# A change to a kernel

A Trainium2 kernel in Tile. Each change is traced through the code before it is run; then its result is given, and at the end why.

## The inputs

From the reference program:

~~~python
kernel_name = 'mk_macaron_d1_jaxref_r4_f99b67'
~~~

The reference program's inputs, by name, type and shape:

~~~text
L0_attn_x: float32 [4, 1024, 512]
L0_attn_Wq: float32 [512, 512]
L0_attn_bq: float32 [512]
L0_attn_Wk: float32 [128, 512]
L0_attn_bk: float32 [128]
L0_attn_Wv: float32 [128, 512]
L0_attn_bv: float32 [128]
L0_attn_Wo: float32 [512, 512]
L0_attn_bo: float32 [512]
L0_ffn_w_gate_up: float32 [4096, 512]
L0_ffn_w_proj: float32 [512, 2048]
~~~

## The kernel

This version passes the check below. Parts that the changes do not touch are left out, as marked.

~~~python
from contextlib import ExitStack
import numpy as np
import concourse.bass as bass
import concourse.tile as tile
from concourse import mybir
from concourse._compat import with_exitstack
from concourse.masks import make_identity
F32 = mybir.dt.float32
BF16 = mybir.dt.bfloat16
F32R = mybir.dt.float32r
AF = mybir.ActivationFunctionType
ALU = mybir.AluOpType
AX = mybir.AxisListType
PSUM = bass.MemoryType.PSUM
DRAM = bass.MemoryType.DRAM
P = 128
D = 512
H = 2048
HQ, HKV, HD = 32, 8, 16
G = HQ // HKV
SLOT = 32
W = 256
GROUP = 64
# ... lines 24 to 26 left out
DC = D // P
HC = H // P
@with_exitstack
def tile_macaron_block(
    ctx: ExitStack,
    tc: tile.TileContext,
    x: bass.AP,
    wq: bass.AP,
    bq: bass.AP,
    wk: bass.AP,
    bk: bass.AP,
    wv: bass.AP,
    bv: bass.AP,
    wo: bass.AP,
    bo: bass.AP,
    w_gate_up: bass.AP,
    w_proj: bass.AP,
# ... lines 44 to 46 left out
):
    nc = tc.nc
    B, T, _ = x.shape
    NT = T // P
    NB = T // 512
    KV = HKV * HD
    const = ctx.enter_context(tc.tile_pool(name="const", bufs=1))
    xpool = ctx.enter_context(tc.tile_pool(name="xpool", bufs=2 * NT))
    small = ctx.enter_context(tc.tile_pool(name="small", bufs=4))
    ident = const.tile([P, P], F32, name="ident")
    make_identity(nc, ident)
    ident16 = const.tile([P, P], BF16, name="ident16")
    nc.vector.tensor_copy(ident16, ident)
    ones = const.tile([P, 1], F32, name="ones")
    nc.gpsimd.memset(ones, 1.0)
    mhalf = const.tile([P, 4], F32, name="mhalf")
    nc.gpsimd.memset(mhalf, -0.5)
    dram = ctx.enter_context(tc.tile_pool(name="dram", bufs=1, space=DRAM))
# ... lines 65 to 150 stand in the diff
        n = len(tiles)
        mv = small.tile([P, n, 2], F32, tag="mv", name=f"mv_{label}")
        for i, t in enumerate(tiles):
            st = small.tile([P, 6], F32, tag="st", name=f"st_{label}_{i}")
            nc.vector.bn_stats(st, t)
            nc.vector.bn_aggr(mv[:, i, :], st)
        var = small.tile([P, n], F32, tag="var", name=f"var_{label}")
        nc.vector.tensor_scalar(var, mv[:, :, 1], LN_EPS, None, ALU.add)
        rstd = small.tile([P, n], F32, tag="rstd", name=f"rstd_{label}")
        inverse_root(rstd, var, n)
        for i, t in enumerate(tiles):
            xn = pool.tile([P, D], F32, tag=tag, name=f"xn_{label}_{i}", bufs=bufs)
            nc.vector.tensor_scalar(
                xn, t, mv[:, i, 0:1], rstd[:, i : i + 1], ALU.subtract, ALU.mult
            )
            yield xn
    def turned(xn, label, ps, tag, dst, low=None):
        pt = ps.tile([P, DC, P], F32, tag=tag, name=f"pxn_{label}")
        for c in range(DC):
            nc.tensor.transpose(pt[:, c, :], xn[:, c * P : (c + 1) * P], ident)
        nc.scalar.copy(dst, pt)
        if low is not None:
# ... lines 173 to 190 stand in the diff
        def normalize(self, k, some, rows, ps, tag):
            if k not in self.inputs:
                pool = self.wp if k % 2 else self.even
                self.inputs[k] = [
                    pool.tile([P, DC, 512], F32R, tag=n, name=f"{n}_{self.label}_{k}", bufs=1)
                    for n in ("xT", "xL")
                ]
            xT, xL = self.inputs[k]
            label = f"{self.label}_{k}_{some[0]}"
            for i, xn in zip(some, normal_rows(self.tiles(k, some), label, rows, "xn")):
# ... lines 201 to 210 stand in the diff
                            pg,
                            lhsT=self.weights[k, hc][:, c, part, :],
                            rhs=xp[:, c, :],
                            start=(c == 0 and n == 0),
# ... lines 215 to 224 stand in the diff
                self.accs[k] = [acc]
            else:
                acc = self.accs[k][0]
                sq = wp.tile([P, 512], F32, tag="sq", name=f"sq_{label}", bufs=1)
                nc.gpsimd.tensor_tensor(sq, h, h, ALU.mult)
                if (k, hc) == self.order[-1]:
# ... lines 231 to 239 stand in the diff
        def project(self, k, hc, parts, some):
            if hc == 0 and 0 in some:
                self.pos[k] = [
                    self.ps.tile([P, D], F32, tag="po", name=f"po_{self.label}_{k}_{i}")
                    for i in range(4)
                ]
            for i in some:
                for n, h in enumerate(parts):
                    nc.tensor.matmul(
                        self.pos[k][i],
                        lhsT=h[:, i * P : (i + 1) * P],
                        rhs=w_pT[hc],
                        start=(hc == 0 and n == 0),
                        stop=(hc == HC - 1 and n == 1),
                    )
        def factors(self, k):
            label = f"{self.label}_{k}"
            pq = self.ps.tile([P, 4], F32, tag="gu", name=f"pq_{label}")
            for i in range(4):
                for n, acc in enumerate(self.accs[k]):
                    nc.tensor.matmul(
                        pq[:, i : i + 1],
                        lhsT=acc[:, i * P : (i + 1) * P],
                        rhs=ones,
                        start=(n == 0),
                        stop=(n == len(self.accs[k]) - 1),
                    )
            ms = small.tile([P, 4], F32, tag="ms", name=f"ms_{label}")
            nc.vector.tensor_scalar(ms, pq, 1.0 / H, RMS_EPS, ALU.mult, ALU.add)
            inv = small.tile([P, 4], F32, tag="inv", name=f"inv_{label}")
            inverse_root(inv, ms, 4)
            half = small.tile([P, 4], F32, tag="half", name=f"half_{label}")
            nc.vector.tensor_scalar(half, inv, 0.5, None, ALU.mult)
            return half
        def end(self, k, half):
            b, tb, which = self.blocks[k]
            for i, t in enumerate(self.tiles(k)):
                nc.vector.scalar_tensor_tensor(
                    t, self.pos[k][i], half[:, i : i + 1], t, ALU.mult, ALU.add
                )
                if which == "z":
                    at = (tb * 4 + i) * P
                    nc.sync.dma_start(out[b, at : at + P, :], t)
                    if b + 2 < B:
                        self.later.append((2 + i, lambda i=i: load_x(b + 2, tb * 4 + i)))
        def run(self):
            with tc.tile_pool(name=f"f{self.label}", bufs=2, reuse_waits="tile") as wp, tc.tile_pool(
# ... lines 287 to 319 stand in the diff
                    self.project(*behind, [0, 1])
                share(n, 4)
                if behind is not None:
                    self.project(*behind, [2, 3])
                    if behind[1] == HC - 1:
                        self.end(behind[0], self.factors(behind[0]))
                rest()
                if short:
                    share(n, 2)
                if k + 1 < len(self.blocks) and 4 <= hc < 12 and hc % 2 == 0:
                    for turn in self.normalize(k + 1, [hc // 2 - 2], self.wp, self.ps, "gu"):
                        self.later.append((hc + 1, turn))
                for step in [step for step in self.later if step[0] == hc]:
                    self.later.remove(step)
                    step[1]()
            for i in range(4):
                for behind in due:
                    self.project(*behind, [i])
                if i == 1:
                    half = self.factors(k)
            self.end(k, half)
            if self.beside is not None:
# ... lines 342 to 347 stand in the diff
            self.issued, self.allowed, self.over, self.at = 0, 0, set(), {}
        def load(self, upto=None):
            if upto is not None:
                self.allowed = max(self.allowed, self.order.index(upto) + 1)
            while self.issued < self.allowed:
                n = self.issued
                if n >= 4 and self.order[n - 4] not in self.over:
                    return
                key = self.order[n]
                name = "_".join(map(str, key))
                tiles = [
                    self.pool.tile([P, T], F32R, tag=t, name=f"{t}_{name}") for t in ("p0", "p1", "p2")
                ]
                self.at[key] = tiles
                self.issued += 1
                LOADERS[key[0]](key, tiles)
        def done(self, key):
            self.over.add(key)
            self.load()
    def load_heads(key, tiles):
        _, b, g = key
        q, k = at[b].d_q, at[b].d_k
        nc.sync.dma_start(
            tiles[0].bitcast(F32), q[g * G * HD : (g + 1) * G * HD].rearrange("m r t -> (m r) t")
        )
        for part in range(2):
            nc.sync.dma_start(
                tiles[1 + part].bitcast(F32),
                k[part, g * HD : (g + 1) * HD]
                .rearrange("d r t -> (d r) t")
                .unsqueeze(0)
                .to_broadcast([G, 2 * HD, T]),
            )
    def load_weights(n):
        def load(key, tiles):
            for i in range(n[0], n[1]):
                nc.sync.dma_start(
                    tiles[i - n[0]].bitcast(F32), d_w[i].rearrange("p c k -> p (c k)")
                )
            if n[0] == 3 and key[1] < B:
                t = tiles[2].bitcast(F32)
                for src, at, m in ((bq, 0, D), (bk, D, KV), (bv, D + KV, KV)):
                    nc.sync.dma_start(t[:, at : at + m], src.partition_broadcast(P))
                for src, at in ((cos, D + 2 * KV), (sin, D + 2 * KV + NT * HD)):
                    nc.sync.dma_start(t[:, at : at + NT * HD], src.rearrange("p i d -> p (i d)"))
        return load
# ... lines 394 to 400 left out
    }
    def attention_input_output(new, old, then):
        n_in = B if new is None else new.b
        with tc.tile_pool(name=f"ai{n_in}", bufs=1, reuse_waits="tile") as wp, tc.tile_pool(
            name=f"aip{n_in}", bufs=1, space=PSUM, reuse_waits="tile"
        ) as ps:
            put = old.project_out(wp, ps, 2 if new is not None else 6) if old is not None else None
            def follow(i):
                if i == 0:
                    for n in range(then.AHEAD):
# ... lines 411 to 416 stand in the diff
                while old.after:
                    old.after.pop(0)()
                for i in range(NT):
                    put(i, range(DC - 1, DC) if i < 6 else range(DC))
                    if 2 <= i < 6:
                        follow(i - 2)
            else:
                steps = new.project_in(wp, ps)
                for n, step in enumerate(steps):
                    step()
                    if put is not None:
                        if 1 <= n < 3:
                            old.after.pop(0)()
                        for i in {3: (0, 1), 4: (2, 3), 8: (4,)}.get(n, ()):
                            put(i, range(DC))
# ... lines 432 to 434 left out
                places.load(("m", n_in, 0))
                if put is not None:
                    for i in range(5, NT):
                        put(i, range(DC))
            for kind in ("out", "t1", "t2"):
                if new is not None or kind == "out":
                    places.done((kind, n_in))
    class Attention:
        STEPS = NB * NT
        ITEMS = NT * 2
        FIRST = 3
        EARLY = (FIRST * ITEMS + 4) * G
        def __init__(self, b):
            self.b = b
            self.d_q = dram.tile([D, 2, T], F32, tag="d_q", name=f"d_q_{b}", bufs=2)
            self.d_k = dram.tile([2, KV, 2, T], F32, tag="d_k", name=f"d_k_{b}", bufs=2)
            self.d_o = dram.tile([HQ, 2, HD, T], F32, tag="d_o", name=f"d_o_{b}", bufs=2)
            self.aT, self.after, self.when = {}, [], 0
            self.counts, self.turns = [0] * G, [0] * HKV
            self.pm, self.mT, self.mrows = {}, {}, {}
            self.early_rows = None
            self.turning = []
        def project_in(self, wp, ps):
# ... lines 458 to 460 left out
            b_qkv = aux[:, : D + 2 * KV]
            cos_sb, sin_sb = (
                aux[:, at : at + NT * HD].rearrange("p (i d) -> p i d", d=HD)
                for at in (D + 2 * KV, D + 2 * KV + NT * HD)
# ... lines 465 to 468 left out
            def normalize(i):
                xTs[i] = wp.tile([P, DC, P], F32, tag="axT", name=f"axT_{b}_{i}", bufs=2)
                rows = self.early_rows if i == 0 else None
                if rows is None:
                    (rows,) = normal_rows([xt[b, i]], f"a_{b}_{i}", wp, "xn")
                turned(rows, f"a_{b}_{i}", ps, "pt", xTs[i])
            def project(i):
# ... lines 476 to 508 left out
            def turn(i):
                qr = rotated.pop(i)
                at = slice(i * P, (i + 1) * P)
                pt = ps.tile([P, DC, P], F32, tag="pqT", name=f"pqT_{b}_{i}")
                pk = ps.tile([P, P], F32, tag="pkT", name=f"pkT_{b}_{i}")
                for c in range(DC):
                    nc.tensor.transpose(pt[:, c, :], qr[:, c * P : (c + 1) * P], ident)
                nc.tensor.transpose(pk, qr[:, D:], ident)
                high = wp.tile([P, DC + 1, P], F32R, tag="high", name=f"qh_{b}_{i}")
                low = wp.tile([P, DC + 1, P], F32R, tag="low", name=f"ql_{b}_{i}")
                for n, src in ((slice(0, DC), pt), (DC, pk)):
                    nc.scalar.copy(high[:, n], src)
                    nc.vector.tensor_tensor(low[:, n], src, high[:, n].bitcast(F32), ALU.subtract)
                for part, t in enumerate((high, low)):
                    nc.sync.dma_start(
                        self.d_q[:, part, at].rearrange("(c p) t -> p c t", p=P),
                        t[:, :DC, :].bitcast(F32),
                    )
                    for r in range(2):
                        nc.sync.dma_start(self.d_k[part, :, r, at], t[:, DC, :].bitcast(F32))
# ... lines 529 to 536 left out
        def divide(self, c, wp):
            b, at = self.b, slice(c * 8, (c + 1) * 8)
            n = 8 * T // P
            narrow = wp.tile([P, n], F32, tag="den", name=f"den_{b}_{c}", bufs=2)
# ... lines 541 to 579 left out
        def maxima(self, j, ps, bufs, passes):
# ... lines 581 to 584 left out
            if g not in self.pm:
                self.pm[g] = ring.tile([P, NT, G, 2], F32, tag="pm", name=f"pm_{self.b}_{g}")
            pm = self.pm[g]
            tag = "sm" if bufs < 4 else "gu"
            s = ps.tile([P, 512], F32, tag=tag, name=f"sm_{self.b}_{g}_{j}_{n}", bufs=bufs)
            at = slice(j * SLOT, (j + 1) * SLOT)
            def step(part):
                if part < 2:
                    nc.tensor.matmul(
                        s,
                        lhsT=q[at, i * P : (i + 1) * P],
                        rhs=k[part][at, half * 512 : (half + 1) * 512],
                        start=(part == 0),
                        stop=(part == 1),
                    )
            def end():
                nc.vector.tensor_reduce(pm[:, i, j, half : half + 1], s, AX.X, ALU.max)
                self.turns[g] += 1
                if self.turns[g] == G * self.ITEMS:
                    self.subtract_maxima(g, ps, bufs)
                    places.done(("m", self.b, g))
            passes.append(step)
            return end
        def subtract_maxima(self, g, ps, bufs):
            b = self.b
            m = small.tile([P, NT, G], F32, tag="m", name=f"m_{b}_{g}")
            nc.vector.tensor_reduce(m, self.pm[g], AX.X, ALU.max, negate=True)
            mst = small.tile([P, G, 2, NT], F32, tag="mst", name=f"mst_{b}_{g}")
            by_head = m.rearrange("p i j -> p j i")
            nc.vector.tensor_copy(mst[:, :, 0, :].bitcast(F32R), by_head)
            nc.vector.tensor_tensor(
                mst[:, :, 1, :].bitcast(F32R), by_head, mst[:, :, 0, :], ALU.subtract
            )
            rows = G * 2 * NT
            tag = "sm" if bufs < 4 else "gu"
            def turn():
                pt = ps.tile([P, 512], F32, tag=tag, name=f"pmT_{b}_{g}", bufs=bufs)
                nc.tensor.transpose(pt[:rows, :P], mst.rearrange("p j r i -> p (j r i)"), ident)
                mrow = small.tile([rows, P], F32R, tag="mrow", name=f"mrow_{b}_{g}", bufs=2)
                nc.vector.tensor_copy(mrow, pt[:rows, :P])
                self.mT[g] = dram.tile([rows, P], F32, tag="d_m", name=f"d_m_{b}_{g}", bufs=HKV)
                nc.sync.dma_start(self.mT[g], mrow.bitcast(F32))
                if g == 0:
                    self.maxima_in(g, ring, 1)
            self.turning.append(turn)
        def maxima_in(self, g, wp, bufs):
            t = wp.tile([P, T], F32R, tag="mT", name=f"mT_{self.b}_{g}", bufs=bufs)
            flat = self.mT[g].rearrange("(j r i) t -> j r (i t)", j=G, r=2)
            for j in range(G):
                nc.sync.dma_start(t[j * SLOT : j * SLOT + 2, :].bitcast(F32), flat[j])
# ... lines 635 to 641 stand in the diff
                (0.8, "s", 1),
            ):
                if share >= at:
                    places.load((kind, self.b, g))
            if n == 4 and self.turning:
                self.turning.pop(0)()
            if share < 0:
                return
            if sum(self.counts) + n <= min(share, 1.0) * self.EARLY:
                passes, ends = [], []
                for e in range(n):
                    ends.append(self.maxima(sum(self.counts) % G, ps, 4, passes))
                together(passes, ends)
        def heads(self, keep):
            b = self.b
            with tc.tile_pool(name=f"ac{b}", bufs=2, reuse_waits="tile") as wp, tc.tile_pool(
                name=f"acp{b}", bufs=1, space=PSUM, reuse_waits="tile"
            ) as ps, tc.manual_schedule():
                self.run(keep, wp, ps)
        def run(self, keep, wp, ps):
            b = self.b
            o = None
            def scores(g, qh, kc, pair, passes):
                name = f"{b}_{g}_{qh}_{kc}_{pair}"
                s = ps.tile([P, 2, 512], F32, tag="s", name=f"s_{name}", bufs=2)
                keys, queries = slice(kc * P, (kc + 1) * P), slice(qh * 512, (qh + 1) * 512)
                q, *k = places.at["s", b, g]
                def step(part):
                    for e in range(2):
                        r = (2 * pair + e) * SLOT
                        at = slice(r, r + (SLOT if part < 2 else 2))
                        nc.tensor.matmul(
                            s[:, e, :],
                            lhsT=k[part][at, keys] if part < 2 else ones_r[at, :],
                            rhs=(q if part < 2 else self.mrows[g])[at, queries],
                            start=(part == 0),
                            stop=(part == 2),
                        )
                w = wp.tile([P, 2, 512], F32, tag="e", name=f"e_{name}", bufs=4)
                def end():
                    nc.scalar.activation(w, s, AF.Exp, scale=1.0 / HD**0.5)
                passes.append(step)
                return w, end
            def weigh(g, qh, kc, es):
# ... lines 686 to 696 left out
                if kc == NT - 1:
# ... lines 698 to 705 left out
                    if qh == NB - 1 and g % 2 == 1:
# ... lines 707 to 710 left out
            places.load(("t2", b + 1) if b + 1 < B else ("out", B))
            for n in range(HKV * self.STEPS):
                g, qh, kc = n // self.STEPS, n // NT % NB, n % NT
                if n % self.STEPS == 4 and g > 0:
                    places.done(("s", b, g - 1))
                if n % self.STEPS > 0 and g + 1 < HKV and g + 1 in self.mT and g + 1 not in self.mrows:
                    self.maxima_in(g + 1, wp, 2)
                if self.after and n in (self.when + 7, self.when + 12):
                    self.after.pop(0)()
                if n == HKV * self.STEPS - 8 and b + 1 < B:
# ... lines 721 to 723 left out
                turn = self.turning.pop(0) if self.turning else None
                first, *sides = pattern[n % 4]
                es = {}
                for pair, heads in zip((first, 1 - first), sides):
                    passes, beside = [], []
                    es[pair], end = scores(g, qh, kc, pair, passes)
                    ends = [end]
                    for j in heads:
                        if n > 0 and self.counts[j] < HKV * self.ITEMS:
                            ends.append(self.maxima(j, ps, 3, beside))
                    together(passes, ends, beside, late=pair != first)
                if late is not None:
                    weigh(*late)
                if turn is not None:
                    turn()
                late = g, qh, kc, es
            weigh(*late)
            places.done(("s", b, HKV - 2))
            places.done(("s", b, HKV - 1))
    def together(passes, ends, beside=(), late=False):
        for part in range(3):
            for step in passes:
                step(part)
            for step in beside:
                if part >= late:
# ... lines 749 to 765 stand in the diff
        places.order += [(kind, b) for kind in ("in", "out", "t1", "t2")]
        places.order += [("m", b, 0), ("m", b, 1), ("m", b, 2), ("s", b, 0)]
        for g in range(Attention.FIRST, HKV):
            places.order += [("m", b, g), ("s", b, g - Attention.FIRST + 1)]
        places.order += [("s", b, g) for g in range(HKV - Attention.FIRST + 1, HKV)]
    places.order.append(("out", B))
    def stage(b):
# ... lines 773 to 779 stand in the diff
    for b in range(B):
        then.run()
        with tc.tile_pool(name=f"out{b}", bufs=1, side="right", reuse_waits="tile") as keep:
            at[b].heads(keep)
            then = stage(b + 1)
            attention_input_output(at[b + 1] if b + 1 < B else None, at[b], then)
    then.run()
def rope_tables(t):
    f = np.float32
    inv = f(1.0) / f(ROPE_BASE) ** (np.arange(0, HD, 2, dtype=f) / f(HD))
    ang = np.arange(t, dtype=f)[:, None] * inv[None, :].astype(f)
    c, s = np.cos(ang), np.sin(ang)
    tables = np.concatenate([c, c], 1), np.concatenate([-s, s], 1)
    return [
        np.ascontiguousarray(a.astype(f).reshape(t // P, P, HD).transpose(1, 0, 2)) for a in tables
# ... lines 795 to 808 left out
def kernel(**inputs):
    import concourse.bacc as bacc
    from concourse.bass_utils import run_bass_kernel_spmd as run
    nc = bacc.Bacc("TRN2", target_bir_lowering=False, num_devices=1)
    arrays = {f"in_{n}_dram": np.ascontiguousarray(inputs[n]) for n in _INS}
# ... lines 814 to 822 left out
    r = run(nc, [arrays], core_ids=[0])
    return r.results[0]["out_0_dram"]
~~~

## The check

Each version is built for the chip and then run in the instruction-level simulator with its race detector on. The run must end, and the outputs must be finite and agree with the reference within bounds. A version can fail by a data race, a semaphore race, a deadlock, NaN or inf, wrong values, a read of memory that it has not written, or a refusal by the build. The simulator fills memory that was never written with NaN and refuses most reads of bytes that still belong to an earlier tile. Tile gives a tile its slot at its first write; tiles of one tag take their slots in the order in which the code first writes them, while other ready work may be reordered; a deadlock over slots is found when the kernel is built.

## Change 1, to the kernel above

~~~diff
--- before.py
+++ after.py
@@ -65,86 +65,20 @@
     d_w = dram.tile([5, P, DC, W], F32, name="d_w")
     ones_r = const.tile([P, P], F32R, name="ones_r")
     nc.vector.tensor_copy(ones_r, ones.to_broadcast([P, P]))
-    d_guT = dram.tile([HC, P, DC * 2 * P], F32, name="d_guT")
+    d_guT = dram.tile([HC, P, DC * 2 * P], BF16, name="d_guT")
     w_pT = [const.tile([P, D], F32R, name=f"w_pT{c}") for c in range(HC)]
-    streamed = ctx.enter_context(tc.tile_pool(name="streamed", bufs=4))
-    vs = const.tile([P, NT, HKV, SLOT], F32, name="vs")
-    nc.gpsimd.memset(vs[:, :, :, HD:], 1.0)
+    streamed = ctx.enter_context(tc.tile_pool(name="streamed", bufs=3))
     xt = {}
     def load_x(b, i):
         t = xpool.tile([P, D], F32, tag="x", name=f"x_{b}_{i}")
         nc.sync.dma_start(t, x[b, i * P : (i + 1) * P, :])
         xt[b, i] = t
-    def gate_up_tile(name):
-        return streamed.tile([P, DC, 2, P], F32R, tag="guT", name=name)
-    def gate_up(label, hc):
-        t = gate_up_tile(f"guT_{label}_{hc}")
-        nc.sync.dma_start(t.rearrange("p c g k -> p (c g k)").bitcast(F32), d_guT[hc])
-        return t
-    def ternary_weights(hc, wp, ps):
-        w = wp.tile([P, 12, P], F32, tag="w", name=f"w_{hc}")
-        r = slice(hc * P, (hc + 1) * P)
-        ru = slice(H + hc * P, H + (hc + 1) * P)
-        nc.sync.dma_start(w[:, 0:4, :], w_gate_up[r, :].rearrange("p (c k) -> p c k", k=P))
-        nc.sync.dma_start(w[:, 4:8, :], w_gate_up[ru, :].rearrange("p (c k) -> p c k", k=P))
-        nc.sync.dma_start(w[:, 8:12, :], w_proj[:, r].rearrange("(c p) k -> p c k", p=P))
-        n = 12 * P
-        ng = n // GROUP
-        def sixteen(name, bufs=1):
-            return wp.tile([P, n], BF16, tag=name, name=f"{name}_{hc}", bufs=bufs)
-        wb = sixteen("wb", 2)
-        nc.scalar.copy(wb, w.rearrange("p c k -> p (c k)"))
-        mean = small.tile([P, ng], F32, tag="wmean", name=f"wmean_{hc}")
-        nc.vector.tensor_reduce(
-            mean, wb.rearrange("p (a k) -> p a k", k=GROUP), AX.X, ALU.add, apply_absolute_value=True
-        )
-        scale = small.tile([P, ng], BF16, tag="wscale", name=f"wscale_{hc}")
-        nc.vector.tensor_scalar(scale, mean, 1.0 / GROUP, 1e-8, ALU.mult, ALU.max)
-        wide = sixteen("wide")
-        nc.scalar.copy(
-            wide.rearrange("p (a k) -> p a k", k=GROUP),
-            scale.unsqueeze(2).to_broadcast([P, ng, GROUP]),
-        )
-        bits = mybir.dt.uint16
-        double = sixteen("double")
-        nc.vector.tensor_scalar(double.bitcast(bits), wb.bitcast(bits), 0x7FFF, None, ALU.bitwise_and)
-        nc.vector.tensor_scalar(double, double, 2.0, None, ALU.mult)
-        mask = double
-        nc.vector.tensor_tensor(mask, double, wide, ALU.is_gt)
-        q = sixteen("wq", 2)
-        nc.vector.tensor_scalar(q.bitcast(bits), wb.bitcast(bits), 0x8000, None, ALU.bitwise_and)
-        nc.vector.tensor_tensor(q.bitcast(bits), q.bitcast(bits), wide.bitcast(bits), ALU.bitwise_or)
-        nc.vector.tensor_tensor(q, q, wb, ALU.subtract)
-        nc.vector.tensor_tensor(q, q, wb, ALU.add)
-        nc.vector.tensor_tensor(q, q, mask, ALU.mult)
-        w_guT = gate_up_tile(f"guT_{hc}")
-        for part in range(3):
-            pt = ps.tile([P, DC, P], BF16, tag="gu", name=f"pw_{hc}_{part}")
-            for c in range(DC):
-                at = (part * DC + c) * P
-                nc.tensor.transpose(pt[:, c, :], q[:, at : at + P], ident16)
-            if part < 2:
-                nc.scalar.copy(w_guT[:, :, part, :], pt)
-            else:
-                nc.scalar.copy(w_pT[hc].rearrange("p (c k) -> p c k", k=P), pt)
-        nc.sync.dma_start(d_guT[hc], w_guT.rearrange("p c g k -> p (c g k)").bitcast(F32))
-        return w_guT
-    def attention_weights(n, wp, ps):
-        src, at, r = [
-            *[(wq, 0, r) for r in range(DC)],
-            (wk, D, 0),
-            (wv, D + KV, 0),
-            *[(wo, D + 2 * KV, r) for r in range(DC)],
-        ][n]
-        w = wp.tile([P, D], F32, tag="wa", name=f"wa_{n}")
-        nc.sync.dma_start(w, src[r * P : (r + 1) * P, :])
-        pt = ps.tile([P, DC, P], F32, tag="gu", name=f"pwa_{n}")
-        for c in range(DC):
-            nc.tensor.transpose(pt[:, c, :], w[:, c * P : (c + 1) * P], ident)
-        wT = wp.tile([P, DC, P], F32, tag="waT", name=f"waT_{n}")
-        nc.scalar.copy(wT, pt)
-        i, at = divmod(at + r * P, W)
-        nc.sync.dma_start(d_w[i, :, :, at : at + P], wT)
+    def narrow_tile(name):
+        return streamed.tile([P, DC, 2, P], BF16, tag="g16", name=name)
+    def widened(t, name):
+        w = streamed.tile([P, DC, 2, P], F32R, tag="guT", name=name)
+        nc.scalar.copy(w, t)
+        return w
     def inverse_root(dst, src, n):
         nc.gpsimd.tensor_tensor(dst, src, mhalf[:, :n], ALU.pow)
     def normal_rows(tiles, label, pool, tag, bufs=1):
@@ -173,18 +107,25 @@
             nc.vector.tensor_tensor(low, pt, dst.bitcast(F32), ALU.subtract)
     class FeedForward:
         AHEAD = 3
-        def __init__(self, blocks, label, prepare=None, beside=None):
-            self.blocks, self.label, self.prepare, self.beside = blocks, label, prepare, beside
-            self.lag = 1 if prepare is not None else 2
+        LAG = 2
+        UNITS = (("h", 2),)
+        def __init__(self, blocks, label, beside=None, begin=0):
+            self.blocks, self.label, self.beside, self.begin = blocks, label, beside, begin
             self.order = [(k, hc) for k in range(len(blocks)) for hc in range(HC)]
             self.inputs, self.pos, self.accs, self.weights = {}, {}, {}, {}
             self.later = []
+            self.narrow = {}
             self.first = tc.tile_pool(name=f"x{label}", bufs=1, reuse_waits="tile")
             self.even = self.first.__enter__()
         def fetch(self, n):
-            if n < len(self.order) and (self.prepare is None or self.order[n][0] > 0):
+            if n < len(self.order):
                 k, hc = self.order[n]
-                self.weights[k, hc] = gate_up(f"{self.label}_{k}", hc)
+                t = self.narrow[n] = narrow_tile(f"g16_{self.label}_{k}_{hc}")
+                nc.sync.dma_start(t.rearrange("p c g k -> p (c g k)"), d_guT[hc])
+        def widen(self, n):
+            if n < len(self.order):
+                k, hc = self.order[n]
+                self.weights[k, hc] = widened(self.narrow.pop(n), f"guT_{self.label}_{k}_{hc}")
         def tiles(self, k, some=range(4)):
             b, tb, _ = self.blocks[k]
             return [xt[b, tb * 4 + i] for i in some]
@@ -201,10 +142,12 @@
                 cut = slice(i * P, (i + 1) * P)
                 yield lambda: turned(xn, f"{label}_{i}", ps, tag, xT[:, :, cut], xL[:, :, cut])
         def hidden(self, k, hc):
-            wp, ps, label = self.wp, self.ps, f"{self.label}_{k}_{hc}"
+            gate, up = self.products(k, hc)
+            return self.halves(*self.squares(k, hc, self.gated(k, hc, gate), up))
+        def products(self, k, hc):
             gu = []
             for part in range(2):
-                pg = ps.tile([P, 512], F32, tag="gu", name=f"gu_{label}_{part}")
+                pg = self.ps.tile([P, 512], F32, tag="gu", name=f"gu_{self.label}_{k}_{hc}_{part}")
                 for c in range(DC):
                     for n, xp in enumerate(self.inputs[k]):
                         nc.tensor.matmul(
@@ -215,10 +158,16 @@
                             stop=(c == DC - 1 and n == 1),
                         )
                 gu.append(pg)
-            sg = wp.tile([P, 512], F32, tag="sg", name=f"sg_{label}", bufs=1)
-            nc.scalar.activation(sg, gu[0], AF.Silu)
-            h = wp.tile([P, 512], F32, tag="h", name=f"h_{label}")
-            nc.vector.tensor_tensor(h, sg, gu[1], ALU.mult)
+            return gu
+        def gated(self, k, hc, gate):
+            sg = self.wp.tile([P, 512], F32, tag="sg", name=f"sg_{self.label}_{k}_{hc}", bufs=1)
+            nc.scalar.activation(sg, gate, AF.Silu)
+            return sg
+        def squares(self, k, hc, sg, up):
+            wp, label = self.wp, f"{self.label}_{k}_{hc}"
+            tag, bufs = self.UNITS[k % len(self.UNITS)]
+            h = wp.tile([P, 512], F32, tag=tag, name=f"h_{label}", bufs=bufs)
+            nc.vector.tensor_tensor(h, sg, up, ALU.mult)
             if hc == 0:
                 acc = wp.tile([P, 512], F32, tag="acc", name=f"acc_{label}")
                 nc.gpsimd.tensor_tensor(acc, h, h, ALU.mult)
@@ -231,9 +180,11 @@
                     self.accs[k].append(sq)
                 else:
                     nc.gpsimd.tensor_tensor(acc, acc, sq, ALU.add)
-            high = wp.tile([P, 512], F32R, tag="high", name=f"high_{label}", bufs=self.lag + 1)
+            return h, label
+        def halves(self, h, label):
+            high = self.wp.tile([P, 512], F32R, tag="high", name=f"high_{label}", bufs=self.LAG + 1)
             nc.scalar.copy(high, h)
-            low = wp.tile([P, 512], F32R, tag="low", name=f"low_{label}", bufs=self.lag + 1)
+            low = self.wp.tile([P, 512], F32R, tag="low", name=f"low_{label}", bufs=self.LAG + 1)
             return (high, low), lambda: nc.vector.tensor_tensor(
                 low, h, high.bitcast(F32), ALU.subtract
             )
@@ -287,33 +238,21 @@
                 name=f"fp{self.label}", bufs=4, space=PSUM, reuse_waits="tile"
             ) as ps:
                 self.wp, self.ps = wp, ps
-                if 0 not in self.inputs:
-                    for turn in self.normalize(0, [0, 1, 2, 3], wp, ps, "gu"):
-                        turn()
-                if self.prepare is not None:
+                with tc.manual_schedule():
                     self.chunks()
-                else:
-                    with tc.manual_schedule():
-                        self.chunks()
             self.first.__exit__(None, None, None)
         def chunks(self):
             last, short = len(self.order) - 1, len(self.order) <= 2 * HC
             def share(n, banks):
                 if self.beside is not None:
-                    self.beside(self.ps, (n - 1) / (last - 2), banks)
+                    self.beside(self.ps, (n - self.begin) / (last - 1 - self.begin), banks)
             due = []
-            for n in range(self.AHEAD):
-                if self.order[n] not in self.weights:
-                    self.fetch(n)
             for n, (k, hc) in enumerate(self.order):
                 self.fetch(n + self.AHEAD)
-                if self.prepare is not None:
-                    made = self.prepare(k, hc, self.ps)
-                    if made is not None:
-                        self.weights[k, hc] = made
                 parts, rest = self.hidden(k, hc)
+                self.widen(n + 1)
                 due.append((k, hc, parts))
-                behind = due.pop(0) if len(due) > self.lag else None
+                behind = due.pop(0) if len(due) > self.LAG else None
                 if short:
                     share(n, 2)
                 if behind is not None:
@@ -342,6 +281,178 @@
                 self.beside(self.ps, 1.0, 4)
             for _, step in self.later:
                 step()
+    class First(FeedForward):
+        UNITS = (("h", 2), ("h1", HC))
+        def run(self):
+            with tc.tile_pool(name="wstage", bufs=1) as stage, tc.tile_pool(
+                name="f0a", bufs=2
+            ) as wp, tc.tile_pool(name="fp0a", bufs=4, space=PSUM) as ps, tc.manual_schedule():
+                self.stage, self.wp, self.ps = stage, wp, ps
+                self.w, self.wb, self.wide, self.twice, self.q = {}, {}, {}, {}, {}
+                self.groups()
+            self.first.__exit__(None, None, None)
+        def load(self, hc):
+            if hc >= HC:
+                return
+            w = self.stage.tile([P, 12, P], F32, tag="w", name=f"w_{hc}")
+            r = slice(hc * P, (hc + 1) * P)
+            ru = slice(H + hc * P, H + (hc + 1) * P)
+            nc.sync.dma_start(w[:, 0:4, :], w_gate_up[r, :].rearrange("p (c k) -> p c k", k=P))
+            nc.sync.dma_start(w[:, 4:8, :], w_gate_up[ru, :].rearrange("p (c k) -> p c k", k=P))
+            nc.sync.dma_start(w[:, 8:12, :], w_proj[:, r].rearrange("(c p) k -> p c k", p=P))
+            self.w[hc] = w
+        def sixteen(self, name, hc, bufs=1):
+            return self.stage.tile([P, 12 * P], BF16, tag=name, name=f"{name}_{hc}", bufs=bufs)
+        def cast(self, hc):
+            if hc < HC:
+                self.wb[hc] = self.sixteen("wb", hc, 3)
+                nc.scalar.copy(self.wb[hc], self.w.pop(hc).rearrange("p c k -> p (c k)"))
+        def double(self, hc):
+            if hc < HC:
+                self.twice[hc] = self.sixteen("twice", hc, 2)
+                nc.scalar.activation(self.twice[hc], self.wb[hc], AF.Abs, scale=2.0)
+        def scales(self, hc):
+            if hc >= HC:
+                return lambda: None
+            ng = 12 * P // GROUP
+            by_group = self.wb[hc].rearrange("p (a k) -> p a k", k=GROUP)
+            mean = small.tile([P, ng], F32, tag="wmean", name=f"wmean_{hc}")
+            nc.vector.tensor_reduce(mean, by_group, AX.X, ALU.add, apply_absolute_value=True)
+            scale = small.tile([P, ng], BF16, tag="wscale", name=f"wscale_{hc}")
+            nc.vector.tensor_scalar(scale, mean, 1.0 / GROUP, 1e-8, ALU.mult, ALU.max)
+            def widen():
+                self.wide[hc] = self.sixteen("wide", hc)
+                nc.scalar.copy(
+                    self.wide[hc].rearrange("p (a k) -> p a k", k=GROUP),
+                    scale.unsqueeze(2).to_broadcast([P, ng, GROUP]),
+                )
+            return widen
+        def signs(self, hc):
+            if hc >= HC:
+                return
+            bits, wide, mask = mybir.dt.uint16, self.wide.pop(hc), self.twice[hc]
+            nc.vector.tensor_tensor(mask, mask, wide, ALU.is_gt)
+            q = self.q[hc] = self.sixteen("wq", hc)
+            nc.vector.tensor_scalar(
+                q.bitcast(bits), self.wb[hc].bitcast(bits), 0x8000, None, ALU.bitwise_and
+            )
+            nc.vector.tensor_tensor(q.bitcast(bits), q.bitcast(bits), wide.bitcast(bits), ALU.bitwise_or)
+        def quantize(self, hc):
+            if hc >= HC:
+                return
+            q, wb, mask = self.q[hc], self.wb.pop(hc), self.twice.pop(hc)
+            nc.vector.tensor_tensor(q, q, wb, ALU.subtract)
+            nc.vector.tensor_tensor(q, q, wb, ALU.add)
+            nc.vector.tensor_tensor(q, q, mask, ALU.mult)
+        def transpose(self, hc):
+            q = self.q.pop(hc)
+            w16 = narrow_tile(f"g16_{hc}")
+            for part in range(3):
+                pt = self.ps.tile([P, DC, P], BF16, tag="gu", name=f"pw_{hc}_{part}")
+                for c in range(DC):
+                    at = (part * DC + c) * P
+                    nc.tensor.transpose(pt[:, c, :], q[:, at : at + P], ident16)
+                if part < 2:
+                    nc.scalar.copy(w16[:, :, part, :], pt)
+                else:
+                    nc.scalar.copy(w_pT[hc].rearrange("p (c k) -> p c k", k=P), pt)
+            nc.sync.dma_start(d_guT[hc], w16.rearrange("p c g k -> p (c g k)"))
+            self.weights[0, hc] = self.weights[1, hc] = widened(w16, f"guT_{hc}")
+        def attention_weights(self, n):
+            src, at, r = [
+                *[(wq, 0, r) for r in range(DC)],
+                (wk, D, 0),
+                (wv, D + KV, 0),
+                *[(wo, D + 2 * KV, r) for r in range(DC)],
+            ][n]
+            w = self.sixteen("wb", f"a{n}", 3).bitcast(F32)[:, :D]
+            nc.sync.dma_start(w, src[r * P : (r + 1) * P, :])
+            def turn():
+                pt = self.ps.tile([P, DC, P], F32, tag="gu", name=f"pwa_{n}")
+                for c in range(DC):
+                    nc.tensor.transpose(pt[:, c, :], w[:, c * P : (c + 1) * P], ident)
+                wT = self.sixteen("twice", f"a{n}", 2).bitcast(F32)[:, :D]
+                wT = wT.rearrange("p (c k) -> p c k", k=P)
+                nc.scalar.copy(wT, pt)
+                i, col = divmod(at + r * P, W)
+                nc.sync.dma_start(d_w[i, :, :, col : col + P], wT)
+            return turn
+        def groups(self):
+            for i in range(4):
+                load_x(0, i)
+            self.load(0)
+            for i in range(4, NT):
+                load_x(0, i)
+            for turn in self.normalize(0, [0, 1, 2, 3], self.wp, self.ps, "gu"):
+                turn()
+            self.cast(0)
+            self.load(1)
+            widen = self.scales(0)
+            widen()
+            self.double(0)
+            self.cast(1)
+            self.load(2)
+            widen = self.scales(1)
+            self.signs(0)
+            self.cast(2)
+            self.load(3)
+            self.double(1)
+            widen()
+            self.quantize(0)
+            units, parts, sg, made = {}, {}, {}, {}
+            def finish(k, c):
+                if (k, c) in made:
+                    units[k, c] = self.squares(k, c, sg.pop((k, c)), made.pop((k, c))[1])
+            def start(k, c):
+                made[k, c] = self.products(k, c)
+                sg[k, c] = self.gated(k, c, made[k, c][0])
+            for i in range(HC + 2):
+                finish(0, i - 1)
+                if 2 <= i:
+                    for some in ([0, 1], [2, 3]):
+                        self.project(0, i - 2, parts[0, i - 2][0], some)
+                widen = self.scales(i + 2)
+                if (0, i - 1) in units:
+                    parts[0, i - 1] = self.halves(*units.pop((0, i - 1)))
+                    parts[0, i - 1][1]()
+                if i < HC:
+                    self.transpose(i)
+                self.signs(i + 1)
+                if i < 2:
+                    for turn in self.normalize(1, [2 * i, 2 * i + 1], self.wp, self.ps, "gu"):
+                        turn()
+                if i >= 2:
+                    start(1, i - 2)
+                self.cast(i + 3)
+                self.load(i + 4)
+                self.double(i + 2)
+                widen()
+                if i >= 2:
+                    finish(1, i - 2)
+                if i < HC:
+                    start(0, i)
+                self.quantize(i + 1)
+                if 2 <= i < 2 + NT:
+                    load_x(1, i - 2)
+            self.end(0, self.factors(0))
+            turns = {}
+            for n in range(2):
+                turns[n] = self.attention_weights(n)
+            for c in range(2):
+                parts[1, c] = self.halves(*units.pop((1, c)))
+                parts[1, c][1]()
+            for c in range(HC):
+                if c + 2 < HC:
+                    parts[1, c + 2] = self.halves(*units.pop((1, c + 2)))
+                self.project(1, c, parts[1, c][0], [0, 1])
+                if c in turns:
+                    turns[c]()
+                self.project(1, c, parts[1, c][0], [2, 3])
+                if c + 2 < HC:
+                    parts[1, c + 2][1]()
+                if c + 2 < 10:
+                    turns[c + 2] = self.attention_weights(c + 2)
+            self.end(1, self.factors(1))
     class Places:
         def __init__(self, pool):
             self.pool, self.order = pool, []
@@ -411,6 +522,8 @@
                         then.fetch(n)
                 for turn in then.normalize(0, [i], wp, ps, "pt"):
                     turn()
+                if i == 3:
+                    then.widen(0)
             if new is None:
                 for i in range(6):
                     put(i, range(DC - 1))
@@ -635,7 +748,7 @@
             self.mrows[g] = t
         def early(self, ps, share, n):
             for at, kind, g in (
-                (0.0, "m", 1),
+                (0.05, "m", 1),
                 (0.3, "m", 2),
                 (0.5, "s", 0),
                 (0.6, "m", self.FIRST),
@@ -749,17 +862,10 @@
                     step(part - late)
         for end in ends:
             end()
-    for b in range(2):
-        for i in range(NT):
-            load_x(b, i)
-    with tc.tile_pool(name="wstage", bufs=2) as stage:
-        def prepare(k, hc, ps):
-            if k == 0:
-                return ternary_weights(hc, stage, ps)
-            if 2 <= hc < 12:
-                attention_weights(hc - 2, stage, ps)
-        FeedForward([(0, tb, "a") for tb in range(NB)], "0a", prepare=prepare).run()
+    First([(0, tb, "a") for tb in range(NB)], "0a").run()
     ring = ctx.enter_context(tc.tile_pool(name="ring", bufs=4, side="right"))
+    vs = ring.tile([P, NT, HKV, SLOT], F32, tag="vs", name="vs", bufs=1)
+    nc.gpsimd.memset(vs[:, :, :, HD:], 1.0)
     places = Places(ring)
     at = [Attention(b) for b in range(B)]
     for b in range(B):
@@ -773,7 +879,7 @@
         blocks = [(b - 1, tb, "z") for tb in range(NB)] if b > 0 else []
         if b + 1 < B:
             blocks += [(b + 1, tb, "a") for tb in range(NB)]
-        return FeedForward(blocks, f"{b}", beside=at[b].early if b < B else None)
+        return FeedForward(blocks, f"{b}", beside=at[b].early if b < B else None, begin=4 if b == 0 else 1)
     places.load(("t2", 0))
     then = stage(0)
     attention_input_output(at[0], None, then)
~~~

### Trace

1. Hunks in order.
 - `d_guT` becomes BF16. `streamed` goes from 4 slots to 3 and holds tags `g16` (2048 B) and `guT` (4096 B). `vs` leaves `const`. `narrow_tile` and `widened` replace the old weight helpers.
 - `FeedForward` loses `prepare` and gains `LAG`, `UNITS`, `narrow`, `widen` and `begin`.
 - `hidden` is split into `products`, `gated`, `squares` and `halves`.
 - `run` and `chunks` lose the fallback `normalize` and first fetches, and gain `self.widen(n + 1)`.
 - New class `First`: tags `w`, `wb`, `twice`, `wide`, `wq`, `h1`, with PSUM tags `gu` and `po` at 4 each.
 - `follow` adds `widen(0)`. The `early` threshold 0.0 becomes 0.05.
 - `vs` goes into `ring`; the first 16 `load_x` calls move into `First.groups`; `begin=4` for b=0.

2. Dtypes. Do the bytes of `d_guT` agree on both sides? `nc.sync.dma_start(d_guT[hc], w16.rearrange(...))` is BF16 to BF16 with 1024 columns, and `fetch` reads into a BF16 tile. No cast occurs, so the Trainium skill's DMA page, which leaves casts to the GpSimd queue, raises no objection. `widened` writes F32R through `nc.scalar.copy`, and bf16 widens exactly. The matmul still sees F32R on both sides.

3. Quantizing arithmetic. The old `double` was `wb & 0x7FFF` times 2. The new one is `AF.Abs, scale=2.0`; ScalarE computes func(scale * in), so it gives |2·wb|, exact in bf16. The compare, sign, OR, subtract, add and mask run in the old order, with `wide` read before it is replaced. Values are unchanged.

4. Staging slots in `groups`, before the loop. `cast(0)` takes wb0 and finishes with w0, so `load(1)` can take the single `w` slot. Then come wide0, twice0, wb1, `load(2)`. `signs(0)` reads wide0 and writes q0; wb2, `load(3)` and twice1 follow. `widen()` writes wide1 after `signs(0)`. `quantize(0)` ends wb0 and twice0. Each slot request follows the last reader in code order.

5. Loop, i=0. `scales(2)` has wb2. `transpose(0)` reads q0, after which `signs(1)` takes the one `wq` slot. `cast(3)` takes wb0's slot, `load(4)` takes w3's, `double(2)` takes twice0's, and wide2 follows `signs(1)`. `quantize(1)` comes last. Middle, i=8: when `cast(11)` runs, wb9, wb10 and wb11 are live, three of three; twice9 and twice10 fill two of two. Last, i=16 and 17: every helper returns for hc ≥ 16, and `scales` returns an empty lambda. No wait points forward.

6. `guT` with three slots. `transpose(i)` takes the slot of i-3, whose last reader is `start(1, i-3)` in trip i-1. At i=3 that is `start(1,0)` in trip 2. `weights[1, hc]` is the same tile and remains live for exactly that long. `g16` has only its store and widening copy as readers.

7. Do the activations deadlock? `sg` has one slot: `start(1,i-2)` fills it, `finish(1,i-2)` empties it before `start(0,i)`, and that one is emptied by `finish(0,i)` at the next trip's top. The `gu` tile `up` follows the same pattern; gate and transposes release within the trip, so four banks suffice. `h1` has 16 slots for 16 tiles that are all kept. `finish(0,15)` runs at i=16 and `finish(1,15)` at i=17, so the retained `sq` of `order[-1]` is the last in its single slot. That closes the sums.

8. Projection. At trip i, `parts[0,i-2]` was made in trip i-1; the first use is i=2, the last i=17 with `parts[0,15]` made at i=16. `pos[0]` takes four `po` banks, `end(0, ...)` reads them, then c=0 takes them for `pos[1]`. In the tail, `high` for c+2 reuses c-1's slot, whose four projections are complete. `low` is written after `project` of c and read two trips later. All 8 PSUM banks are used and none exceeded.

9. Attention weights. `sixteen("wb", ..., 3).bitcast(F32)[:, :D]` views 1536 bf16 elements as 768 fp32 and takes 512. a0, a1 and a2 fill three slots; a3 is requested after `turns[0]()`. `twice` rotates through two. c+2 reaches 9, so all ten pieces of `d_w` are written.

10. SBUF during `First`, T=1024 (the `aux` row holds 768 + 32·NT columns, 1024 at NT=8).
 - const: 512+256+32+32+512+32768 = 34112.
 - xpool 32768, streamed 18432, visible `small` tags about 4096, even inputs 16384.
 - stage: 6144+9216+6144+3072+3072 = 27648.
 - wp: sg 2048, h 4096, h1 32768, acc 4096, sq 2048, high 6144, low 6144, xn 2048, odd inputs 16384 = 75776.
 - Sum 209216 B against about 212992 B (208 KiB). About 3.7 KB remains; `vs` left in `const` would have overflowed it. Later phases grow by 2048 B in `streamed` while `vs` merely moves; their totals cannot be formed from the printed lines.

11. Streaming phase. Who writes the first weights now that `chunks` no longer fetches? `follow(0)` fetches 0 to 2 and `follow(3)` runs `then.widen(0)`; the final call shows `follow(i - 2)` for i 2 to 5. For `new` present, the calling lines 432 to 434 are left out. In trip n, `fetch(n + 3)` takes the `g16` slot of n, widened in trip n-1; `widen(n + 1)` takes the `guT` slot of n-2, whose products are over. `self.weights[k, hc]` exists before `products` in every trip.

12. `vs` and `early`. `vs` is bound and its ones columns set after `First.run()` and before any Attention method runs; one tile in one slot never rotates. With begin 4, order 32: share is (n-4)/26 and EARLY is 208, so 8 items per trip match 2+4+2 banks. A rounding miss is made up at n=31 and the last `beside`. `m` 1 loads at 0.05 and is needed after 64 items, share near 0.3. Negative shares return early.

13. Inputs. x tiles of b=0 are issued before `normalize(0, ...)`; tiles 4 to 7 are normalized at i=0 and 1, before `start(1,0)`. `load_x(1, 0..7)` runs at i=2 to 9, and xpool has 16 slots. `end(0)` alters only tiles 0 to 3, which k=1 does not read.

14. Weighing. No fault follows from the printed lines. The riskiest new access is `weights[1, hc]` sharing a three-slot `guT` tile across two trips; `start(1, i - 2)` in trip i, before `transpose(i + 1)`, closes it. Residual risk lies in the narrow SBUF margin and the unprinted callers of `follow`. The forecast is that the version should pass.

Verdict before the run: it passes the check (chance of passing: 80 in 100).

### Result

The version passed the check.

## Why change 1 passed

A near version deadlocked:

~~~text
DeadlockException: Deadlock detected!
Tile h_0a_0_3_641 (needed by I-642, InstTensorTensor from kernel.py::168) is waiting for a slot of tag 'h' of pool 'f0a' (bufs=2); all of that tag's slots are held by h_0a_1_0_505, h_0a_1_1_611.
Tile gu_0a_1_2_0_688 (needed by I-689, InstMatmult from kernel.py::152) is waiting for a slot of tag 'gu' of pool 'fp0a' (bufs=4); all of that tag's slots are held by gu_0a_0_3_1_625, pw_4_0_663, pw_4_1_669, pw_4_2_675.
If the tiles on a line above must be live at the same time, raise bufs= for their tag or give some of them another tag.
  line 924, in kernel: with tile.TileContext(nc) as tc:
~~~

From that version to this one:

~~~diff
--- before.py
+++ after.py
@@ -109,4 +109,5 @@
         AHEAD = 3
         LAG = 2
+        UNITS = (("h", 2),)
         def __init__(self, blocks, label, beside=None, begin=0):
             self.blocks, self.label, self.beside, self.begin = blocks, label, beside, begin
@@ -165,5 +166,6 @@
         def squares(self, k, hc, sg, up):
             wp, label = self.wp, f"{self.label}_{k}_{hc}"
-            h = wp.tile([P, 512], F32, tag="h", name=f"h_{label}")
+            tag, bufs = self.UNITS[k % len(self.UNITS)]
+            h = wp.tile([P, 512], F32, tag=tag, name=f"h_{label}", bufs=bufs)
             nc.vector.tensor_tensor(h, sg, up, ALU.mult)
             if hc == 0:
@@ -281,4 +283,5 @@
                 step()
     class First(FeedForward):
+        UNITS = (("h", 2), ("h1", HC))
         def run(self):
             with tc.tile_pool(name="wstage", bufs=1) as stage, tc.tile_pool(
~~~

In `First.groups` the two blocks have different lifetimes. Block 0's `h` is split by `halves` in the trip that makes it. Block 1's `h` comes from `finish(1, i - 2)` and stays in `units` until `self.halves(*units.pop(...))` in the tail after the loop. The line that keeps this right is `UNITS = (("h", 2), ("h1", HC))`, read in `squares` by `self.UNITS[k % len(self.UNITS)]`: block 1 gets 16 slots for 16 kept tiles, and block 0 keeps two slots of its own.

The near version put both on `h` with two slots. Trip 2 leaves `h_0a_1_0` held and trip 3 leaves `h_0a_1_1`. In trip 4 `finish(0, 3)` needs `h_0a_0_3`, as the message says, and no slot can come free before the tail.

The second line of the message follows, likely thus: `gu_0a_0_3_1` cannot be read without that `h`. The ScalarE copy in `halves` waits for it too, and under `manual_schedule` the copies that empty `pw_4_0`, `pw_4_1` and `pw_4_2` stand behind it. These four fill `gu`, so `gu_0a_1_2_0` waits.

The rule, from code and message: a slot is free only after its tile's last use, read or write, so a tag needs as many slots as tiles kept at once.

On a chip. No chip run of this version is shown, and a pass in the simulator leaves that open.

The trace in hindsight. Step 7 decided it: "`h1` has 16 slots for 16 tiles that are all kept" is the line the near run confirms. It did not walk block 0's two `h` slots, yet the code closes them: `finish(0, i - 1)` and the `halves` that uses it up stand in one trip.

The sum in step 10 recounts to 209216 B, about 3.7 KB under about 208 KiB, and 8192 B of `vs` would have overflowed it. Step 11 left the callers of `follow` in left-out lines open, and step 12 rests on left-out lines of `maxima`. The pass settles, for the simulator, both doubts of step 14: the space margin and those callers.

To carry over. When a software-pipelined loop keeps one block's tiles until a later phase while another block rotates through the same tag, count the tiles held at the loop's end against `bufs`, and check that the kept ones have a tag of their own.
